# A change to a kernel

A Trainium2 kernel in raw Bass. Each change is traced through the code before it is run; then its result is given, and at the end why.

## The inputs

The reference program's inputs, by name, type and shape:

~~~text
x: float32 [8, 256, 512]
ctx_2048: float32 [8, 256, 512]
L0_xattn_encoding: float32 [2, 1, 1, 512, 16]
L0_xattn_Wq: float32 [256, 256]
L0_xattn_bq: float32 [256]
L0_xattn_Wk: float32 [256, 256]
L0_xattn_bk: float32 [256]
L0_xattn_Wv: float32 [256, 256]
L0_xattn_bv: float32 [256]
L0_xattn_Wm: float32 [256, 256]
L0_xattn_bm: float32 [256]
L0_ffn_gate_w: float32 [64, 512]
L0_ffn_gate_up_proj: float32 [64, 512, 384]
L0_ffn_down_proj: float32 [64, 192, 512]
L0_ffn_shared_gate_w: float32 [384, 512]
L0_ffn_shared_up_w: float32 [384, 512]
L0_ffn_shared_down_w: float32 [512, 384]
L1_xattn_Wq: float32 [256, 256]
L1_xattn_bq: float32 [256]
L1_xattn_Wk: float32 [256, 256]
L1_xattn_bk: float32 [256]
L1_xattn_Wv: float32 [256, 256]
L1_xattn_bv: float32 [256]
L1_xattn_Wo: float32 [256, 256]
L1_xattn_bo: float32 [256]
L1_ffn_w1: float32 [512, 512]
L1_ffn_w3: float32 [512, 512]
L1_ffn_w2: float32 [512, 512]
L1_ffn_wr: float32 [8, 512]
~~~

## The kernel

This version passes the check below. Parts that the changes do not touch are left out, as marked.

~~~python
from contextlib import ExitStack
import concourse.bass as bass
from concourse import mybir
F32 = mybir.dt.float32
F32R = mybir.dt.float32r
BF16 = mybir.dt.bfloat16
I32 = mybir.dt.int32
U32 = mybir.dt.uint32
ALU = mybir.AluOpType
ACT = mybir.ActivationFunctionType
AX = mybir.AxisListType
B, C, N = 8, 256, 512
CT = C // 128
TILES = B * CT
H, HD = 16, 16
MT = N // 128
QUAD = 4
QUADS = H // QUAD
PAIRS = H // 2
STEPS = QUADS * MT
LEAD = 2 * MT
BANKS = 3
PROBS = 3
# ... lines 24 to 31 left out
ROOT_BITS = float(0x5F3759DF)
E_N, TOP, CAP, I_N = 64, 6, 128, 192
SI = 2 * I_N
# ... lines 35 to 41 stand in the diff
    def __init__(self, engine, sem):
        self.engine, self.sem, self.base, self.n = engine, sem, 0, 0
    def __call__(self, instruction):
        self.n += 1
        instruction.then_inc(self.sem, 1)
        self.engine.wait_ge(self.sem, self.base + self.n)
def prepared(nc, mem):
    def on_pool(pool):
        pool.memset(mem["ident"][:], 0.0).then_inc(mem["made"], 1)
        pool.wait_ge(mem["made"], 1)
# ... lines 52 to 71 stand in the diff
            return ctx.enter_context(nc.sbuf_tensor(tag + name, shape, F32))
        self.nc, self.mem, self.tiles, self.first = nc, mem, tiles, mem["moment_runs"]
        mem["moment_runs"] += runs
        self.moment = sb("moment", [128, tiles, 2])
        self.var, self.err, self.rstd, self.minus = (
            sb(n, [128, tiles]) for n in ("var", "err", "rstd", "minus"))
    def mean_of(self, i):
        return self.moment[:, i, 0:1]
    def minus_mean_of(self, i):
        return self.minus[:, i:i + 1]
    def done(self, run):
        return MOMENT_OPS * (self.first + run + 1)
    def rstd_of(self, i):
        return self.rstd[:, i:i + 1] if isinstance(i, int) else self.rstd[:, bass.ds(i, 1)]
    def chain(self, dve, run, done):
        chain = Chain(dve, self.mem["moments_chain"])
        chain.base, chain.n = MOMENT_OPS * (self.first + run), done
        return chain
    def variances(self, dve, stats, run, some):
        chain = self.chain(dve, run, 0)
        for i in range(self.tiles)[some]:
            last = dve.bn_aggr(self.moment[:, i, :], stats[:, i, :])
        chain(last)
        chain(dve.tensor_scalar(self.minus[:, some], self.moment[:, some, 0], -1.0, None, ALU.mult))
        chain(dve.tensor_scalar(self.var[:, some], self.moment[:, some, 1], EPS, None, ALU.add))
    def reciprocals(self, dve, run, some):
        chain = self.chain(dve, run, 3)
        r, err, var = self.rstd[:, some], self.err[:, some], self.var[:, some]
        chain(dve.tensor_scalar(err.bitcast(I32), var.bitcast(I32), 1, None, ALU.logical_shift_right))
        chain(dve.tensor_scalar(r.bitcast(I32), err.bitcast(I32), -1.0, ROOT_BITS, ALU.mult, ALU.add))
        for _ in range(3):
            chain(dve.tensor_tensor(err, r, r, ALU.mult))
# ... lines 104 to 110 stand in the diff
        def sb(name, shape, dt):
            return ctx.enter_context(nc.sbuf_tensor(tag + name, shape, dt))
        def pb(name, shape, dt):
            return ctx.enter_context(nc.psum_tensor(tag + name, shape, dt))
        def sem(name):
            return ctx.enter_context(nc.semaphore(tag + name))
        qst = [sb(f"qst{p}", [128, PAIRS, N], F32R) for p in range(2)]
        kst = [sb(f"kst{p}", [128, PAIRS, N], F32R) for p in range(2)]
        probs = [sb(f"probs{n}", [128, QUAD, N], F32) for n in range(PROBS)]
        vz = [sb(f"vz{p}", [128, MT, H, 2 * HD], F32) for p in range(2)]
        wq, wk, wv, wo = (sb(n, [128, CT, C], F32) for n in ("wq", "wk", "wv", "wo"))
        biases = sb("biases", [128, 4, CT], F32)
        bo_all = sb("bo_all", [128, CT], F32)
# ... lines 124 to 142 left out
        st = pb("st", [128, BANKS, N], F32)
# ... lines 144 to 146 left out
        scr_u = nc.dram_tensor(tag + "scr_u", [2, H, 2 * HD, N], F32, kind="Internal").ap()
        scr_r = nc.dram_tensor(tag + "scr_r", [2, H, N], F32, kind="Internal").ap()
        keys_in, weights_in = sem("keys_in"), sem("weights_in")
        ones_set = sem("ones_set")
        ctx_in = [sem(f"ctx_in{p}") for p in range(2)]
# ... lines 152 to 157 stand in the diff
        vz_set = sem("vz_set")
        sc_made = sem("sc_made")
        max_set = sem("max_set")
# ... lines 161 to 175 left out
        key_dmas = 16 * 2
        turn_dmas = 16 * 5
        weight_dmas = 16 * 3
        STACK_DMAS = 16 * 6
# ... lines 180 to 191 stand in the diff
        sc_use, t_use, user_of = {}, {}, []
        for gs in range(B * STEPS):
            for j in range(QUAD):
# ... lines 195 to 204 left out
        def evacuated(name, b):
            if name == "bo":
                return bo_set, 1
            if name[0] == "v":
                return vz_set, 2 * b + int(name[1]) + 1
            if name[0] == "o":
                return x_set, 2 * b + int(name[1]) + 1
# ... lines 212 to 221 stand in the diff
                sp.dma_start(context[b % 2][:], dram["ctx"][b].rearrange("(t p) n -> p t n", p=128))\
                  .then_inc(ctx_in[b % 2], 16)
            def load_stacks(name, b):
                m, t, p = number(name, b), int(name[1]), b % 2
                sp.wait_ge(parts_set, m + 1)
                if b >= 2:
                    sp.wait_ge(st_made, QUAD * (STEPS * (b - 2) + STEPS // 2 * (t + 1)))
# ... lines 229 to 251 left out
            def load_values(b):
# ... lines 253 to 258 left out
                for t in range(CT):
                    sp.dma_start(att[:, t, :], scr_u[b % 2, 8 * t:8 * (t + 1), 0:HD, :]).then_inc(values_in, 16)
            def store_reciprocals(b):
                sp.wait_ge(rden_set, b + 1)
                if b >= 1:
                    sp.wait_ge(rfull_in, 32 * b)
                own(sp)
                sp.dma_start(scr_r[b % 2].rearrange("h (c f) -> h c f", f=64), rden[:]).then_inc(rden_stored, 16)
            def load_reciprocals(b):
                sp.wait_ge(rden_stored, 16 * (b + 1))
                if b >= 1:
                    sp.wait_ge(att_set, 2 * b)
                own(sp)
# ... lines 272 to 278 stand in the diff
            sp.dma_start(wq[:], dram["wq"]).then_inc(weights_in, 16)
            if rotary:
                sp.dma_start(sign[:], dram["sign"]).then_inc(turn_in, 16)
                for t, n in ((sin_t, 1), (cos_t, 0)):
                    for e in range(2):
                        sp.dma_start(t[64 * e:64 * (e + 1), :], dram["enc"][n].unsqueeze(1).broadcast_to([HD, 4, N]))\
                          .then_inc(turn_in, 16)
            for t, name in ((wv, "wv"), (wo, "wo")):
                sp.dma_start(t[:], dram[name]).then_inc(weights_in, 16)
            load_context(1)
# ... lines 289 to 295 stand in the diff
            load_stacks("k0", 1)
            def body(b):
                for s in range(STEPS):
                    quad, at = s // MT, s % MT
                    if s in LOADED and b + LOADED[s][1] < B:
# ... lines 301 to 305 left out
                        store_values(QUADS * b - 1)
                    if at == 2 and QUADS * b + quad + 1 < QUADS * B:
# ... lines 308 to 319 stand in the diff
            load_values(B - 1)
            store_reciprocals(B - 1)
            load_reciprocals(B - 1)
        @block.tensor
        def _(pe):
# ... lines 325 to 330 stand in the diff
                                       start=(c == 0 and t == 0), stop=(c == CT - 1), skip_group_check=True)
                    if c == CT - 1:
                        mm.then_inc(bo_made, 1)
                elif name[0] in "qk":
                    if c == 0 and name[0] == "q":
# ... lines 336 to 343 stand in the diff
                                   start=(c == 0), stop=(c == CT - 1))
                    if c == CT - 1:
                        mm.then_inc(qk_made, 1)
                elif name[0] == "v":
# ... lines 348 to 350 left out
                    for k in range(CT):
                        mm = pe.matmul(bank[:, C * c:C * (c + 1)], context[p][:, k, 128 * mt:128 * (mt + 1)],
                                       wv[:, k, :], start=(k == 0), stop=(k == CT - 1))
                    if c == 1:
                        mm.then_inc(v_made, 1)
                elif name[0] == "o":
# ... lines 357 to 359 left out
                    mm = pe.matmul(bank[:], wo[:, c, 128 * t:128 * (t + 1)], att[:, c, :],
                                   start=(c == 0), stop=(c == CT - 1))
                    if c == CT - 1:
                        mm.then_inc(o_made, 1)
            def plain_scores(gs, pair):
# ... lines 365 to 369 left out
                for e in range(2):
                    at = ROWS * e
                    ring_free(pe, sc_use[gs, 2 * pair + e])
                    pe.matmul(sc[:, sc_use[gs, 2 * pair + e] % BANKS, :],
                              qst[p][at:at + SCORE_K, i, 128 * nt:128 * (nt + 1)],
                              kst[p][at:at + SCORE_K, i, :], start=True, stop=True).then_inc(sc_made, 1)
# ... lines 376 to 392 left out
            def weigh(g):
                b, quad, mt = g // STEPS, g // MT % QUADS, g % MT
                q = g // MT
                pe.wait_ge(exp_set, QUAD * g + 4)
# ... lines 397 to 401 left out
                for j in range(QUAD):
                    mm = pe.matmul(o_ps[32 * j:32 * (j + 1), :], vz[b % 2][:, mt, QUAD * quad + j, :],
                                   probs[g % PROBS][:, j, :], start=(mt == 0), stop=(mt == MT - 1))
                mm.then_inc(pv_done, 1)
            banks = [misc, st[:, 0, :], st[:, 1, :], st[:, 2, :]]
            def first_half(n, c):
                if c == 0 and n >= len(banks):
                    pe.wait_ge(*evacuated(*FIRST[n - len(banks)]))
# ... lines 410 to 464 left out
        def _(act):
# ... lines 466 to 504 left out
            def exponentials(g, pair):
                for e in range(2):
                    n = QUAD * g + 2 * pair + e
                    act.wait_ge(st_made, n + 1)
                    if e == 0 and pair == 0 and g >= PROBS:
                        act.wait_ge(pv_done, g - PROBS + 1)
                    nc.scalar.activation(probs[g % PROBS][:, 2 * pair + e, :], st[:, n % BANKS, :], ACT.Exp,
                                         scale=scale).then_inc(exp_set, 1)
# ... lines 513 to 533 left out
        def _(dve):
# ... lines 535 to 551 left out
            def maximum(gs, j):
# ... lines 553 to 555 left out
                dve.wait_ge(sc_made, QUAD * gs + j + 1)
# ... lines 557 to 559 left out
            def cut_first(name):
                m = number(name, 0)
                shuffle_unit(name, 0)
                dve.wait_ge(qf_set, m + 1)
                q = qf[m][:]
                hi, lo = (halves[m][:, n, :] for n in range(2))
                if rotary:
                    dve.wait_ge(shuf_set, m + 1)
                    chain(dve.tensor_tensor(shuf[m][:], shuf[m][:], sin_t[:], ALU.mult))
                    chain(dve.tensor_tensor(q, q, cos_t[:], ALU.mult))
# ... lines 570 to 588 stand in the diff
                for j in range(QUAD):
# ... lines 590 to 595 stand in the diff
                    return
                name, b = unit
                if name in QK:
                    shuffle_unit(name, b)
                elif name[0] == "o":
                    t = int(name[1])
                    dve.wait_ge(o_made, 2 * b + t + 1)
                    dve.scalar_tensor_tensor(X[:, CT * b + t, :], misc[:], bo_all[:, t:t + 1], X[:, CT * b + t, :],
                                             ALU.add, ALU.add).then_inc(x_set, 1)
            def moments_of(b, t):
                dve.wait_ge(x_set, CT * b + t + 1)
# ... lines 607 to 613 left out
            def step(g):
                b, quad, at = g // STEPS, g // MT % QUADS, g % MT
                s, gs = g % STEPS, g + LEAD
                for j in range(QUAD):
                    if gs < B * STEPS:
                        maximum(gs, j)
                if at == 1:
# ... lines 621 to 634 stand in the diff
                    moments_of(b - 2, 1)
            for g in range(B * STEPS):
                step(g)
            moments_of(B - 2, 1)
            invert(B - 1)
# ... lines 640 to 644 left out
        def _(pool):
            chained = 0
            def rotate_and_cut(name, b):
# ... lines 648 to 651 left out
                if rotary:
# ... lines 653 to 658 left out
                    pool.tensor_tensor(q, q, sh, ALU.add).then_inc(pool_chain, 1)
# ... lines 660 to 667 left out
                pool.tensor_scalar(wide[:], q, SPLITTER, 0.0, ALU.mult, ALU.add).then_inc(pool_chain, 1)
# ... lines 669 to 672 left out
                pool.wait_ge(pool_chain, chained + 3)
                pool.tensor_tensor(lo, q, hi, ALU.subtract).then_inc(parts_set, 1)
# ... lines 675 to 681 stand in the diff
                    normal = pool.tensor_scalar(xn[:, t, :], X[:, i, :], norm.minus_mean_of(i), norm.rstd_of(i),
                                                ALU.add, ALU.mult)
# ... lines 684 to 702 stand in the diff
                        rotate_and_cut(CUT[s][0], b + CUT[s][1])
                    if s == SCALED and b >= 1:
                        scale_values(b - 1)
            def scale_values(b):
                for t in range(CT):
                    pool.wait_ge(values_in, 32 * (b + 1))
                    pool.wait_ge(rfull_in, 32 * (b + 1))
                    pool.tensor_tensor(att[:, t, :], att[:, t, :], rfull[:, t, :], ALU.mult).then_inc(att_set, 1)
            for b in range(B):
# ... lines 712 to 718 stand in the diff
        def sb(name, shape, dt):
            return ctx.enter_context(nc.sbuf_tensor("m0" + name, shape, dt))
        def pb(name, shape, dt):
            return ctx.enter_context(nc.psum_tensor("m0" + name, shape, dt))
        def sem(name):
            return ctx.enter_context(nc.semaphore("m0" + name))
# ... lines 725 to 734 left out
        before = sb("before", [128, 128], BF16)
# ... lines 736 to 747 left out
        kept = sb("kept", [128, E_N], F32)
        weight = sb("weight", [128, E_N], F32)
        slot = sb("slot", [128, E_N], F32)
        slots8 = sb("slots8", [128, 8], F32)
        dropped = sb("dropped", [128, 8], F32)
# ... lines 753 to 762 stand in the diff
        eo = [sb(f"eo{p}", [128, N], F32) for p in range(2)]
        tp = [pb(f"tp{p}", [128, KT, 128], F32) for p in range(2)]
        wide = [pb(f"wide{p}", [128, N], F32) for p in range(2)]
        logits, place = (pb(n, [128, N], F32)[:, 0:E_N] for n in ("logits", "place"))
        down = [pb(f"down{p}", [128, N], F32) for p in range(2)]
        weights_in = [sem(f"weights_in{n}") for n in range(2)]
        experts_in = [sem(f"experts_in{r}") for r in range(RING)]
# ... lines 770 to 772 left out
        wide_made, silu_set, hid_set = sem("wide_made"), sem("silu_set"), sem("hid_set")
        chosen_set, place_made, place_read = sem("chosen_set"), sem("place_made"), sem("place_read")
# ... lines 775 to 788 stand in the diff
        ROUTE_OPS = 21
        CONSTS = 9
        choices_f, tokens_f = choices[:].bitcast(F32), tokens[:].bitcast(F32)
# ... lines 792 to 801 left out
        def _(sp):
            for n, t, name in ((0, gate_w, "gate_w"), (0, sg_w, "shared_gate"), (1, su_w, "shared_up"),
                               (1, sd_w, "shared_down")):
                sp.dma_start(t[:], d[name]).then_inc(weights_in[n], 16)
            def load_expert(e, r):
                sp.dma_start(w1[r][:], d["gate_up"][e].rearrange("(p t) i -> p t i", t=KT)).then_inc(experts_in[r], 16)
                sp.dma_start(w2[r][:, 0, :], d["down"][e][0:128, :]).then_inc(experts_in[r], 16)
                sp.dma_start(w2[r][128 - REST:128, 1, :], d["down"][e][128:I_N, :]).then_inc(experts_in[r], 16)
            for r in range(RING):
                load_expert(r, r)
# ... lines 812 to 843 stand in the diff
                p = kt % 2
                pe.wait_ge(xl_set, t + 1)
                if not first:
                    pe.wait_ge(xT_set, t - 1)
                for k in range(KT):
                    mm = pe.transpose(tp[p][:, k, :], xl[kt % AHEAD][:, 128 * k:128 * (k + 1)], ident[:])
                mm.then_inc(turned, 1)
            def shared_down(t, kt, p):
                pe.wait_ge(hid_set, t + 1)
                if kt >= 1:
                    pe.wait_ge(added, t)
                for k in range(SI // 128):
                    mm = pe.matmul(down[p][:], hid[p][:, 128 * k:128 * (k + 1)], sd_w[:, k, :],
                                   start=(k == 0), stop=(k == SI // 128 - 1))
                mm.then_inc(down_made, 1)
            def tile(kt, t):
# ... lines 860 to 863 left out
                for k in range(KT):
                    mm = pe.matmul(logits, xT[p][:, k, :], gate_w[:, k, :], start=(k == 0), stop=(k == KT - 1))
                mm.then_inc(logits_made, 1)
                if kt > 0:
                    pe.wait_ge(hid_set, t)
                for n, w in enumerate((sg_w, su_w)):
                    if kt == 0 and n == 1:
                        pe.wait_ge(weights_in[1], 32)
                    for m in range(SI // 128):
                        for k in range(KT):
                            mm = pe.matmul(wide[n][:, 128 * m:128 * (m + 1)], w[:, k, 128 * m:128 * (m + 1)],
                                           xT[p][:, k, :], start=(k == 0), stop=(k == KT - 1))
                    mm.then_inc(wide_made, 1)
# ... lines 877 to 886 left out
            pe.wait_ge(weights_in[0], 32)
            pe.wait_ge(consts_set, CONSTS)
# ... lines 889 to 900 stand in the diff
                pe.wait_ge(hx_set, e + 1)
                if ke >= 2:
                    pe.wait_ge(eo_set, e - 1)
                pe.matmul(down[p][:], hx[p][:, 0, :], w2[r][:, 0, :], start=True, stop=False)
                pe.matmul(down[p][:], hx[p][:, 1, :], w2[r][:, 1, :], start=False, stop=True).then_inc(out_made, 1)
            def expert(e, ke, r):
                p = r % 2
                pe.wait_ge(experts_in[r], 48 // RING * (e - r) + 48)
                pe.wait_ge(gxT_set, e + 1)
                if ke >= 2:
                    pe.wait_ge(hx_set, e - 1)
                for m in range(2 * I_N // 128):
                    for k in range(KT):
                        mm = pe.matmul(wide[p][:, 128 * m:128 * (m + 1)], w1[r][:, k, 128 * m:128 * (m + 1)],
                                       gxT[p][:, k, :], start=(k == 0), stop=(k == KT - 1))
                mm.then_inc(both_made, 1)
                if ke < E_N - 1:
                    turn_tokens(e + 1, ke + 1, (r + 1) % RING)
                if ke > 0:
                    out_of(e - 1, ke - 1, (r - 1) % RING)
            pe.wait_ge(added, TILES + 1)
# ... lines 922 to 932 left out
        def _(act):
            def turned_out(t, p):
                act.wait_ge(turned, t + 1)
                nc.scalar.copy(xT[p][:], tp[p][:]).then_inc(xT_set, 1)
# ... lines 937 to 951 left out
            def tokens_out(e, ke, p):
                act.wait_ge(gx_turned, e + 1)
                if ke >= 2:
                    act.wait_ge(both_made, e - 1)
                nc.scalar.copy(gxT[p][:], tp[p][:]).then_inc(gxT_set, 1)
            def expert(e, ke, p):
                act.wait_ge(both_made, e + 1)
                if ke > 0:
                    act.wait_ge(hx_set, e)
                nc.scalar.activation(sg[:, 0, :], wide[p][:, 0:128], ACT.Silu).then_inc(sg_set, 1)
                nc.scalar.activation(sg[128 - REST:128, 1, :], wide[p][0:REST, 256:384], ACT.Silu).then_inc(sg_set, 1)
                if ke < E_N - 1:
                    tokens_out(e + 1, ke + 1, 1 - p)
# ... lines 965 to 973 left out
        def _(dve):
# ... lines 975 to 977 left out
            dve.sem_inc(added, 1)
# ... lines 979 to 985 left out
            def add_shared(t, p):
                dve.wait_ge(down_made, t + 1)
                dve.tensor_tensor(X[:, t, :], down[p][:], X[:, t, :], ALU.add).then_inc(added, 1)
            def tile(kt, t):
# ... lines 990 to 992 left out
                dve.tensor_reduce(nmax[:], logits, AX.X, ALU.max, negate=True).then_inc(nmax_set, 1)
# ... lines 994 to 1006 left out
                dve.tensor_tensor(so_far[1 - p][:], so_far[p][:], chosen[p][:], ALU.add).then_inc(chosen_set, 1)
# ... lines 1008 to 1018 left out
                dve.sem_inc(place_read, 1)
# ... lines 1020 to 1029 left out
                dve.tensor_reduce(choices_f[:, t, :, 1], matches[:], AX.X, ALU.add).then_inc(index_set, 1)
# ... lines 1031 to 1035 left out
            normalise(0, 0)
            over_tiles(dve, tile)
            add_shared(TILES - 1, 1)
# ... lines 1039 to 1045 stand in the diff
                dve.wait_ge(sg_set, 2 * e + 2)
                if ke >= 2:
                    dve.wait_ge(out_made, e - 1)
                dve.tensor_tensor(hx[p][:, 0, :], wide[p][:, 128:256], sg[:, 0, :], ALU.mult)
                rest = slice(128 - REST, 128)
                dve.tensor_tensor(hx[p][rest, 1, :], wide[p][rest, 256:384], sg[rest, 1, :], ALU.mult)\
                   .then_inc(hx_set, 1)
                if ke > 0:
                    expert_out(e - 1, ke - 1, 1 - p)
            dve.wait_ge(tokens_in, 16)
# ... lines 1056 to 1063 left out
        def _(pool):
# ... lines 1065 to 1068 left out
            pool.iota(first_slot_i[:], pattern=[[1, E_N]], base=1, channel_multiplier=0).then_inc(consts_set, 1)
            pool.memset(empty[:, :, 0], T_N).then_inc(consts_set, 1)
            pool.memset(empty[:, :, 1], 0).then_inc(consts_set, 1)
            pool.memset(nought[:], 0.0).then_inc(consts_set, 1)
            pool.iota(choices[:, :, :, 0], pattern=[[128, TILES], [0, TOP]], base=0, channel_multiplier=1)\
                .then_inc(consts_set, 1)
            for r in range(RING):
                last = pool.memset(w2[r][0:128 - REST, 1, :], 0.0)
            last.then_inc(consts_set, 1)
# ... lines 1078 to 1084 stand in the diff
                for k in range(TOP):
                    pool.indirect_dma_start(out=table, out_offset=bass.IndirectOffsetOnAxis(
# ... lines 1087 to 1116 stand in the diff
    with ExitStack() as ctx:
        def sb(name, shape, dt):
            return ctx.enter_context(nc.sbuf_tensor("m1" + name, shape, dt))
        def pb(name, shape, dt):
            return ctx.enter_context(nc.psum_tensor("m1" + name, shape, dt))
        def sem(name):
            return ctx.enter_context(nc.semaphore("m1" + name))
# ... lines 1124 to 1136 left out
        tp = [pb(f"tp{p}", [128, KT, 128], F32) for p in range(2)]
        first = [pb(f"first{p}", [128, KT, 128], F32) for p in range(2)]
# ... lines 1139 to 1141 left out
        weights_in = [sem(f"weights_in{n}") for n in range(2)]
# ... lines 1143 to 1150 left out
        def own(engine):
            engine.sem_inc(mem["passed"], 1)
        norm = Moments(nc, ctx, "m1", mem, TILES, 1)
# ... lines 1154 to 1164 left out
        def _(sp):
            for n, t, name in ((0, wr, "wr"), (0, w1, "w1"), (1, w3, "w3"), (1, w2, "w2")):
                sp.dma_start(t[:], d[name]).then_inc(weights_in[n], 16)
# ... lines 1168 to 1171 left out
            sp.dma_start(out[0].rearrange("(t p) n -> p t n", p=128), X[:, 0:CT, :]).then_inc(x_out, 16)
            sp.wait_ge(x_out, 16 * B)
        @block.tensor
        def _(pe):
            def turn(t, kt, p):
# ... lines 1177 to 1179 left out
                for k in range(KT):
                    mm = pe.transpose(tp[p][:, k, :], xl[p][:, 128 * k:128 * (k + 1)], ident[:])
# ... lines 1182 to 1189 left out
            def gather(t, p, start, stop):
                pe.wait_ge(h2_set, t + 1)
                pe.wait_ge(gates_set, t + 1)
                pe.matmul(acc[:], gates[p][:], h2[p][:], start=start, stop=stop).then_inc(gathered, 1)
# ... lines 1194 to 1237 left out
        def _(act):
# ... lines 1239 to 1248 left out
            def tile(kt, t):
# ... lines 1250 to 1256 left out
                nc.scalar.activation(h1[p][:], first[p][:], ACT.Silu).then_inc(h1_set, 1)
# ... lines 1258 to 1270 left out
        def _(dve):
# ... lines 1272 to 1279 left out
            def tile(kt, t):
# ... lines 1281 to 1283 left out
                dve.tensor_reduce(nmax[:], small[:, 0:R_N], AX.X, ALU.max, negate=True).then_inc(nmax_set, 1)
# ... lines 1285 to 1312 left out
            chain(dve.tensor_tensor(X[0:R_N, 0, :], acc[:], X[0:R_N, 0, :], ALU.add))
def program(nc, d, out):
    with ExitStack() as ctx:
        X = ctx.enter_context(nc.sbuf_tensor("X", [128, TILES, N], F32))
# ... lines 1317 to 1323 stand in the diff
            mem[name] = ctx.enter_context(nc.semaphore(name))
# ... lines 1325 to 1334 stand in the diff
    a = {k: np.asarray(v) for k, v in inputs.items()}
    def tiles(w):
        return np.ascontiguousarray(w.reshape(-1, 128, w.shape[1]).transpose(1, 0, 2))
    def by_head(w):
        return w.reshape(HD, H, *w.shape[1:]).swapaxes(0, 1).reshape(w.shape)
# ... lines 1340 to 1342 left out
    for layer, last, order in (("L0", "m", by_head), ("L1", "o", lambda w: w)):
# ... lines 1344 to 1376 left out
~~~

## The check

Each version is built for the chip and then run in the instruction-level simulator with its race detector on. The run must end, and the outputs must be finite and agree with the reference within bounds. A version can fail by a data race, a semaphore race, a deadlock, NaN or inf, wrong values, a read of memory that it has not written, or a refusal by the build. The simulator fills memory that was never written with NaN and refuses most reads of bytes that still belong to an earlier tile.

## Change 1, to the kernel above

~~~diff
--- before.py
+++ after.py
@@ -35,7 +35,8 @@
 SLOTS = E_N * CAP
 KT = N // 128
 AHEAD = 4
-RING = 4
+RING = 8
+GATHERED = 4
 REST = I_N - 128
 T_N = TILES * 128
 class Chain:
@@ -52,20 +53,57 @@
         pool.affine_select(out=mem["ident"][:], in_=mem["ident"][:], compare_op=ALU.not_equal, fill=1.0, base=0,
                            pattern=[[-1, 128]], channel_multiplier=1).then_inc(mem["made"], 1)
     return on_pool
-def loading(nc, ctx, tag, X, mem, x):
-    x_in = [ctx.enter_context(nc.semaphore(f"{tag}x_in{n}")) for n in range(B // 2)]
-    stats_chain = ctx.enter_context(nc.semaphore(f"{tag}stats_chain"))
-    def on_sync(sp, batches):
+class Loaded:
+    runs = 2
+    def __init__(self, nc, ctx, X, mem, x):
+        self.X, self.mem, self.x = X, mem, x
+        self.x_in = [ctx.enter_context(nc.semaphore(f"x_in{n}")) for n in range(B // 2)]
+    def run_of(self, b):
+        return int(b >= 2)
+    def on_sync(self, sp, batches):
         for b in batches:
-            sp.dma_start(X[:, CT * b:CT * (b + 1), :], x[b].rearrange("(t p) n -> p t n", p=128))\
-              .then_inc(x_in[b // 2], 16)
-    def on_vector(dve, n):
-        dve.wait_ge(x_in[n], 32)
+            sp.dma_start(self.X[:, CT * b:CT * (b + 1), :], self.x[b].rearrange("(t p) n -> p t n", p=128))\
+              .then_inc(self.x_in[b // 2], 16)
+    def stats_on_vector(self, dve, n):
+        dve.wait_ge(self.x_in[n], 32)
         for i in range(2 * CT * n, 2 * CT * (n + 1)):
-            last = dve.bn_stats(mem["stats"][:, i, :], X[:, i, :])
-        last.then_inc(stats_chain, 1)
-        dve.wait_ge(stats_chain, n + 1)
-    return on_sync, on_vector
+            last = dve.bn_stats(self.mem["stats"][:, i, :], self.X[:, i, :])
+        return last
+class Collected:
+    runs = B
+    def __init__(self, nc, ctx, X, mem):
+        self.X, self.mem = X, mem
+        self.rows_in = [[ctx.enter_context(nc.semaphore(f"rows_in{p}{t}")) for t in range(CT)] for p in range(2)]
+        self.rows_added = ctx.enter_context(nc.semaphore("rows_added"))
+    def run_of(self, b):
+        return b
+    def offset(self, i, k):
+        return bass.IndirectOffsetOnAxis(self.mem["index"][:, i, k:k + 1].bitcast(U32), 0)
+    def first_on_pool(self, pool, buffers):
+        for t in range(CT):
+            for k in range(TOP):
+                pool.indirect_dma_start(out=buffers[TOP * t + k], out_offset=None, in_=self.mem["expert_rows"],
+                                        in_offset=self.offset(t, k)).then_inc(self.rows_in[0][t], 16)
+    def round_on_pool(self, pool, b, k):
+        for t in range(CT):
+            rows_in = self.rows_in[b % 2][t]
+            if TOP * (b // 2) + k:
+                pool.wait_ge(rows_in, 16 * (TOP * (b // 2) + k))
+            pool.sem_inc(self.mem["passed"], 1)
+            pool.indirect_dma_start(out=self.X[:, CT * b + t, :], out_offset=None, in_=self.mem["expert_rows"],
+                                    in_offset=self.offset(CT * b + t, k), compute_op=ALU.add).then_inc(rows_in, 16)
+    def first_on_vector(self, dve, buffers):
+        for t in range(CT):
+            dve.wait_ge(self.rows_in[0][t], 16 * TOP)
+            for k in range(TOP):
+                dve.tensor_tensor(self.X[:, t, :], self.X[:, t, :], buffers[TOP * t + k], ALU.add)\
+                   .then_inc(self.rows_added, 1)
+                dve.wait_ge(self.rows_added, TOP * t + k + 1)
+    def stats_on_vector(self, dve, b):
+        for t in range(CT):
+            dve.wait_ge(self.rows_in[b % 2][t], 16 * TOP * (b // 2 + 1))
+            last = dve.bn_stats(self.mem["stats"][:, CT * b + t, :], self.X[:, CT * b + t, :])
+        return last
 class Moments:
     def __init__(self, nc, ctx, tag, mem, tiles, runs):
         def sb(name, shape):
@@ -104,7 +142,7 @@
             chain(dve.scalar_tensor_tensor(err, err, -0.5, var, ALU.mult, ALU.mult))
             chain(dve.scalar_tensor_tensor(r, err, 1.5, r, ALU.add, ALU.mult))
         assert chain.n == MOMENT_OPS, chain.n
-def attention(nc, tag, dram, X, mem, scale, rows, start_on_pool=None):
+def attention(nc, tag, dram, X, mem, scale, rows, collected, start_on_pool=None):
     rotary = "enc" in dram
     ident = mem["ident"]
     with ExitStack() as ctx:
@@ -152,6 +190,7 @@
         xn_set = sem("xn_set")
         bo_made, qk_made, v_made, o_made, t_made = (sem(n + "_made") for n in ("bo", "qk", "v", "o", "t"))
         bo_set = sem("bo_set")
+        stats_chain = sem("stats_chain")
         qf_set = sem("qf_set")
         parts_set = sem("parts_set")
         stacks_in = {"k": sem("k_in"), "q": sem("q_in")}
@@ -180,12 +219,15 @@
         UNITS = ((("k1", 1), ("q1", 1)), (("v0", 1), ("v1", 1)), (("k0", 2), ("q0", 2)), (("o0", -1), ("o1", -1)))
         CUT = {2: ("k1", 1), 6: ("q1", 1), 10: ("k0", 2), 12: ("q0", 2)}
         LOADED = {6: ("k1", 1), 10: ("q1", 1), 14: ("k0", 2), 0: ("q0", 1)}
-        SCALED, NORMALISED = 8, 5
+        SCALED, NORMALISED = 6, 5
+        ROUNDS = (1, 3, 4, 7, 9, 11)
         OF_ROWS = {"k": (0, 1, 0), "q": (0, 0, 1)}
         def unit_of(b, quad, second):
             name, ahead = UNITS[quad][second]
             return (name, b + ahead) if 0 <= b + ahead < B else None
-        FIRST = [("k0", 0), ("q0", 0), ("bo", 0), ("v0", 0), ("v1", 0), ("k1", 0), ("q1", 0), ("k0", 1), ("q0", 1)]
+        FIRST = [("k0", 0), ("bo", 0), ("v0", 0), ("v1", 0)]
+        FIRST.insert(4 if collected else 1, ("q0", 0))
+        FIRST += [("k1", 0), ("q1", 0), ("k0", 1), ("q0", 1)]
         O_QUAD = 3
         def number(name, b):
             return 4 * b + QK.index(name)
@@ -212,10 +254,12 @@
             return qf_set, number(name, b) + 1
         def own(engine):
             engine.sem_inc(mem["passed"], 1)
-        norm = Moments(nc, ctx, tag, mem, TILES, 2)
-        first, rest_of = slice(0, 2 * CT), slice(2 * CT, TILES)
-        rows_on_sync, rows_on_vector = rows
+        norm = Moments(nc, ctx, tag, mem, TILES, rows.runs)
         block = ctx.enter_context(nc.Block())
+        def ones_beside(engine):
+            for p in range(2):
+                engine.memset(vz[p][:, :, :, HD:2 * HD], 1.0).then_inc(ones_set, 1)
+                engine.memset(kst[p][:].bitcast(F32), 1.0).then_inc(ones_set, 1)
         @block.sync
         def _(sp):
             def load_context(b):
@@ -272,7 +316,8 @@
                 for t in range(CT):
                     sp.dma_start(rfull[:, t, :], scr_r[b % 2, 8 * t:8 * (t + 1)].unsqueeze(1)
                                  .broadcast_to([8, HD, N])).then_inc(rfull_in, 16)
-            rows_on_sync(sp, range(2))
+            if not collected:
+                rows.on_sync(sp, range(2))
             load_context(0)
             for t, name in ((wk, "wk"), (biases, "biases")):
                 sp.dma_start(t[:], dram[name]).then_inc(keys_in, 16)
@@ -289,7 +334,8 @@
             sp.wait_ge(ones_set, 4)
             load_stacks("k0", 0)
             load_stacks("q0", 0)
-            rows_on_sync(sp, range(2, B))
+            if not collected:
+                rows.on_sync(sp, range(2, B))
             for name in ("k1", "q1"):
                 load_stacks(name, 0)
             store_row_max(0)
@@ -308,12 +354,12 @@
                         store_row_max(QUADS * b + quad + 1)
                     if s == 3 and b >= 1:
                         load_values(b - 1)
+                    if s == 3 and b >= 1:
+                        store_reciprocals(b - 1)
                     if s == 4 and b >= 1:
-                        store_reciprocals(b - 1)
+                        load_reciprocals(b - 1)
                     if s in (5, 9, 13):
                         store_values(QUADS * b + quad - 1)
-                    if s == 6 and b >= 1:
-                        load_reciprocals(b - 1)
             for b in range(B):
                 body(b)
             store_values(QUADS * B - 1)
@@ -325,6 +371,8 @@
             pe.wait_ge(mem["made"], 2)
             def product(name, b, bank, c):
                 p = b % 2
+                if b == 0 and c == 0:
+                    pe.wait_ge(*((keys_in, key_dmas) if name[0] == "k" else (weights_in, weight_dmas)))
                 if name == "bo":
                     for t in range(CT):
                         mm = pe.matmul(bank[:, t:t + 1], wo[:, c, 128 * t:128 * (t + 1)], biases[:, 2, c:c + 1],
@@ -336,8 +384,6 @@
                         pe.wait_ge(xn_set, b + 1)
                     elif c == 0:
                         pe.wait_ge(ctx_in[p], 16 * (b // 2 + 1))
-                    if b == 0 and c == 0:
-                        pe.wait_ge(*((keys_in, key_dmas) if name[0] == "k" else (weights_in, weight_dmas)))
                     w, src = (wq, xn) if name[0] == "q" else (wk, context[p])
                     t = int(name[1])
                     mm = pe.matmul(bank[:], w[:, c, 128 * t:128 * (t + 1)], src[:, c, :],
@@ -570,19 +616,33 @@
                     chain(dve.tensor_tensor(q, q, shuf[m][:], ALU.add))
                 chain(dve.tensor_scalar(hi.bitcast(I32), q.bitcast(I32), HALF_BITS, None, ALU.bitwise_and))
                 dve.tensor_tensor(lo, q, hi, ALU.subtract).then_inc(parts_set, 1)
-            rows_on_vector(dve, 0)
-            norm.variances(dve, mem["stats"], 0, first)
-            norm.reciprocals(dve, 0, first)
+            stats_chained = Chain(dve, stats_chain)
+            def moments_of_run(run, tiles):
+                norm.variances(dve, mem["stats"], run, tiles)
+                norm.reciprocals(dve, run, tiles)
+            def moments_of_batch(b):
+                stats_chained(rows.stats_on_vector(dve, b))
+                moments_of_run(b, slice(CT * b, CT * (b + 1)))
+            if collected:
+                ones_beside(dve)
+                cut_first("k0")
+                rows.first_on_vector(dve, [probs[n][:, j, :] for n in range(PROBS) for j in range(QUAD)])
+                moments_of_batch(0)
+            else:
+                stats_chained(rows.stats_on_vector(dve, 0))
+                moments_of_run(0, slice(0, 2 * CT))
             normalise_first()
             if rotary:
                 dve.wait_ge(turn_in, turn_dmas)
                 chain(dve.tensor_scalar(sin_t[:], sin_t[:], sign[:], None, ALU.mult))
                 dve.sem_inc(sin_set, 1)
-            cut_first("k0")
+            if not collected:
+                cut_first("k0")
             cut_first("q0")
             dve.wait_ge(bo_made, 1)
             dve.wait_ge(keys_in, key_dmas)
-            dve.tensor_tensor(bo_all[:], st[:, 1, 0:CT], biases[:, 3, :], ALU.add).then_inc(bo_set, 1)
+            dve.tensor_tensor(bo_all[:], st[:, FIRST.index(("bo", 0)) - 1, 0:CT], biases[:, 3, :], ALU.add)\
+                   .then_inc(bo_set, 1)
             for name in ("k1", "q1"):
                 shuffle_unit(name, 0)
             for gs in range(LEAD):
@@ -590,6 +650,8 @@
                     maximum(gs, j)
                 if gs == MT + 1:
                     shuffle_unit("k0", 1)
+                    if collected:
+                        moments_of_batch(1)
             shuffle_unit("q0", 1)
             def unit_out(unit):
                 if unit is None:
@@ -621,14 +683,14 @@
                     unit_out(unit_of(b, quad, 0))
                 if at == 3:
                     unit_out(unit_of(b, quad, 1))
-                if s == 3 and b >= 1:
+                if s == 2 and b >= 1:
                     invert(b - 1)
-                if g < B // 2 - 1:
-                    rows_on_vector(dve, g + 1)
-                if g == 3:
-                    norm.variances(dve, mem["stats"], 1, rest_of)
-                if g == 5:
-                    norm.reciprocals(dve, 1, rest_of)
+                if collected and s == 4 and b + 2 < B:
+                    moments_of_batch(b + 2)
+                if not collected and g < B // 2 - 1:
+                    stats_chained(rows.stats_on_vector(dve, g + 1))
+                if not collected and g == 3:
+                    moments_of_run(1, slice(2 * CT, TILES))
                 if b >= 1 and quad == O_QUAD and at == 2:
                     moments_of(b - 1, 0)
                 if b >= 2 and s == 0:
@@ -675,7 +737,7 @@
                 chained += 3
             def normalise(b):
                 pool.wait_ge(qf_set, number("q1", b - 1) + 1)
-                pool.wait_ge(mem["moments_chain"], norm.done(b // 2 > 0))
+                pool.wait_ge(mem["moments_chain"], norm.done(rows.run_of(b)))
                 own(pool)
                 for t in range(CT):
                     i = CT * b + t
@@ -684,19 +746,29 @@
                 normal.then_inc(xn_set, 1)
             if start_on_pool:
                 start_on_pool(pool)
-            for p in range(2):
-                pool.memset(vz[p][:, :, :, HD:2 * HD], 1.0).then_inc(ones_set, 1)
-                pool.memset(kst[p][:].bitcast(F32), 1.0).then_inc(ones_set, 1)
+            if collected:
+                rows.first_on_pool(pool, [probs[n][:, j, :] for n in range(PROBS) for j in range(QUAD)])
+            else:
+                ones_beside(pool)
             if rotary:
                 pool.wait_ge(turn_in, turn_dmas)
                 pool.wait_ge(sin_set, 1)
-            for name in ("k1", "q1"):
+            for n, name in enumerate(("k1", "q1")):
+                if collected:
+                    for k in range(3 * n, 3 * (n + 1)):
+                        rows.round_on_pool(pool, 1, k)
                 rotate_and_cut(name, 0)
             normalise(1)
-            for name in ("k0", "q0"):
+            for n, name in enumerate(("k0", "q0")):
+                if collected:
+                    rows.round_on_pool(pool, 2, n)
                 rotate_and_cut(name, 1)
             def body(b):
                 for s in range(STEPS):
+                    if collected and b == 0 and s < TOP - 2:
+                        rows.round_on_pool(pool, 2, s + 2)
+                    if collected and s in ROUNDS and b + 3 < B:
+                        rows.round_on_pool(pool, b + 3, ROUNDS.index(s))
                     if s == NORMALISED and b + 2 < B:
                         normalise(b + 2)
                     if s in CUT and b + CUT[s][1] < B and (b or s):
@@ -712,7 +784,7 @@
                 body(b)
             scale_values(B - 1)
 def mixture(nc, d, X, mem):
-    ident, sums = mem["ident"], mem["sums"]
+    ident, index, expert_rows = mem["ident"], mem["index"], mem["expert_rows"]
     table = nc.dram_tensor("table", [SLOTS, 2], I32, kind="Internal").ap()
     token_rows = nc.dram_tensor("token_rows", [T_N + 1, N], F32, kind="Internal").ap()
     with ExitStack() as ctx:
@@ -753,10 +825,9 @@
         matches = sb("matches", [128, TOP, E_N], F32)
         empty = sb("empty", [128, E_N, 2], I32)
         nought = sb("nought", [1, N], F32)
-        index = sb("index", [128, TILES, 8], I32)
         choices = sb("choices", [128, TILES, TOP, 2], I32)
         tokens = sb("tokens", [128, E_N, 2], I32)
-        gx = [sb(f"gx{r}", [128, N], F32) for r in range(RING)]
+        gx = [sb(f"gx{r}", [128, N], F32) for r in range(GATHERED)]
         gxT = [sb(f"gxT{p}", [128, KT, 128], F32) for p in range(2)]
         sg = sb("sg", [128, 2, 128], F32)
         hx = [sb(f"hx{p}", [128, 2, 128], F32) for p in range(2)]
@@ -775,14 +846,13 @@
         down_made, added = sem("down_made"), sem("added")
         index_set = sem("index_set")
         xl_stored = [sem(f"xl_stored{n}") for n in range(AHEAD)]
-        x_stored, table_clear, scattered, tokens_in = (
-            sem(n) for n in ("x_stored", "table_clear", "scattered", "tokens_in"))
+        table_clear, scattered, tokens_in = (sem(n) for n in ("table_clear", "scattered", "tokens_in"))
         route_chain = sem("route_chain")
-        gx_in = [sem(f"gx_in{r}") for r in range(RING)]
+        gx_in = [sem(f"gx_in{r}") for r in range(GATHERED)]
         gx_turned, gxT_set = sem("gx_turned"), sem("gxT_set")
         both_made, sg_set, hx_set = sem("both_made"), sem("sg_set"), sem("hx_set")
         out_made, eo_set = sem("out_made"), sem("eo_set")
-        rows_added = sem("rows_added")
+        eo_stored = [sem(f"eo_stored{p}") for p in range(2)]
         def own(engine):
             engine.sem_inc(mem["passed"], 1)
         norm = Moments(nc, ctx, "m0", mem, TILES, 1)
@@ -812,32 +882,31 @@
             sp.wait_ge(consts_set, CONSTS)
             sp.dma_start(table.rearrange("(c e) j -> c e j", e=E_N), empty[:]).then_inc(table_clear, 16)
             sp.dma_start(token_rows[T_N:T_N + 1, :], nought[:]).then_inc(table_clear, 16)
+            sp.dma_start(expert_rows[SLOTS:SLOTS + 1, :], nought[:]).then_inc(table_clear, 16)
             def rows_of(tensor, t):
                 return tensor[128 * t:128 * (t + 1), :] if isinstance(t, int) else tensor[bass.ds(128 * t, 128), :]
-            def store_sums(t):
-                sp.wait_ge(added, t + 2)
-                own(sp)
-                sp.dma_start(rows_of(sums, t), X[:, t, :] if isinstance(t, int) else X[:, bass.ds(t, 1), :])\
-                  .then_inc(x_stored, 16)
             def tile(kt, t):
                 n = kt % AHEAD
                 sp.wait_ge(xl_set, t + 1)
                 own(sp)
                 sp.dma_start(rows_of(token_rows, t), xl[n][:]).then_inc(xl_stored[n], 16)
-                if kt > 0:
-                    store_sums(t - 1)
             over_tiles(sp, tile)
-            store_sums(TILES - 1)
             sp.wait_ge(scattered, 16 * TOP * TILES)
             sp.dma_start(tokens[:], table.rearrange("(c e) j -> c e j", e=E_N)).then_inc(tokens_in, 16)
-            def expert(e, r):
-                sp.wait_ge(out_made, e + 1)
+            slots = expert_rows[0:SLOTS, :].rearrange("(c e) n -> c e n", e=E_N)
+            def store_expert(e, r):
+                sp.wait_ge(eo_set, e + 1)
                 own(sp)
-                load_expert(e + RING, r)
+                sp.dma_start(slots[:, e, :] if isinstance(e, int) else slots[:, bass.ds(e, 1), :], eo[r % 2][:])\
+                  .then_inc(eo_stored[r % 2], 16)
             with sp.Fori(0, E_N // RING - 1) as i:
                 for r in range(RING):
-                    expert(RING * i + r, r)
-            sp.wait_ge(rows_added, 16 * E_N)
+                    store_expert(RING * i + r, r)
+                    load_expert(RING * i + r + RING, r)
+            for r in range(RING):
+                store_expert(E_N - RING + r, r)
+            for p in range(2):
+                sp.wait_ge(eo_stored[p], 16 * E_N // 2)
         @block.tensor
         def _(pe):
             def turn(t, kt, first):
@@ -889,12 +958,12 @@
             over_tiles(pe, tile)
             shared_down(TILES - 1, TILES - 1, 1)
             def turn_tokens(e, ke, r):
-                p = r % 2
-                pe.wait_ge(gx_in[r], 16 // RING * (e - r) + 16)
+                p, g = r % 2, r % GATHERED
+                pe.wait_ge(gx_in[g], 16 // GATHERED * (e - g) + 16)
                 if ke >= 2:
                     pe.wait_ge(gxT_set, e - 1)
                 for k in range(KT):
-                    mm = pe.transpose(tp[p][:, k, :], gx[r][:].rearrange("c (h t) -> c t h", t=KT)[:, k, :], ident[:])
+                    mm = pe.transpose(tp[p][:, k, :], gx[g][:].rearrange("c (h t) -> c t h", t=KT)[:, k, :], ident[:])
                 mm.then_inc(gx_turned, 1)
             def out_of(e, ke, r):
                 p = r % 2
@@ -1039,7 +1108,7 @@
             def expert_out(e, ke, p):
                 dve.wait_ge(out_made, e + 1)
                 if ke >= 2:
-                    dve.wait_ge(rows_added, 16 * (e - 1))
+                    dve.wait_ge(eo_stored[p], 16 // 2 * (e - p))
                 weight_of = tokens_f[:, e, 1:2] if isinstance(e, int) else tokens_f[:, bass.ds(e, 1), 1]
                 dve.tensor_scalar(eo[p][:], down[p][:], weight_of, None, ALU.mult).then_inc(eo_set, 1)
             def expert(e, ke, p):
@@ -1078,7 +1147,7 @@
             for p in range(2):
                 last = pool.memset(hx[p][0:128 - REST, 1, :], 0.0)
             last.then_inc(consts_set, 1)
-            pool.wait_ge(table_clear, 32)
+            pool.wait_ge(table_clear, 48)
             for t in range(TILES):
                 pool.wait_ge(index_set, t + 1)
                 own(pool)
@@ -1087,30 +1156,17 @@
                         index[:, t, k:k + 1].bitcast(U32), 0), in_=choices[:, t, k, :], in_offset=None,
                         bounds_check=SLOTS - 1, oob_is_err=False).then_inc(scattered, 16)
             def gather(e):
-                if e >= RING:
-                    pool.wait_ge(gx_turned, e - RING + 1)
+                if e >= GATHERED:
+                    pool.wait_ge(gx_turned, e - GATHERED + 1)
                     own(pool)
-                pool.indirect_dma_start(out=gx[e % RING][:], out_offset=None, in_=token_rows,
+                pool.indirect_dma_start(out=gx[e % GATHERED][:], out_offset=None, in_=token_rows,
                                         in_offset=bass.IndirectOffsetOnAxis(tokens[:, e, 0:1].bitcast(U32), 0))\
-                    .then_inc(gx_in[e % RING], 16)
-            def add_rows(e):
-                pool.wait_ge(eo_set, e + 1)
-                if e > 0:
-                    pool.wait_ge(rows_added, 16 * e)
-                own(pool)
-                pool.indirect_dma_start(out=sums, out_offset=bass.IndirectOffsetOnAxis(
-                    tokens[:, e, 0:1].bitcast(U32), 0), in_=eo[e % 2][:], in_offset=None,
-                    bounds_check=T_N - 1, oob_is_err=False, compute_op=ALU.add).then_inc(rows_added, 16)
+                    .then_inc(gx_in[e % GATHERED], 16)
             pool.wait_ge(tokens_in, 16)
             for n in range(AHEAD):
                 pool.wait_ge(xl_stored[n], 16 * TILES // AHEAD)
-            for e in range(RING):
+            for e in range(E_N):
                 gather(e)
-            pool.wait_ge(x_stored, 16 * TILES)
-            for e in range(E_N):
-                if e + RING < E_N:
-                    gather(e + RING)
-                add_rows(e)
 R_N, R_TOP = 8, 2
 def routed_sum(nc, d, X, mem, out):
     ident = mem["ident"]
@@ -1317,7 +1373,8 @@
         mem = {
             "ident": ctx.enter_context(nc.sbuf_tensor("ident", [128, 128], F32)),
             "stats": ctx.enter_context(nc.sbuf_tensor("stats", [128, TILES, 6], F32)),
-            "sums": nc.dram_tensor("sums", [T_N, N], F32, kind="Internal").ap(),
+            "index": ctx.enter_context(nc.sbuf_tensor("index", [128, TILES, 8], I32)),
+            "expert_rows": nc.dram_tensor("expert_rows", [SLOTS + 1, N], F32, kind="Internal").ap(),
             "moment_runs": 0,
         }
         for name in ("passed", "moments_chain", "made"):
@@ -1325,10 +1382,9 @@
         layers = [{k: d[f"{layer}_{k}"] for k in ("wq", "wk", "wv", "wo", "biases")} | {"ctx": d["ctx_2048"]}
                   for layer in ("L0", "L1")]
         attention(nc, "a0", layers[0] | {"enc": d["enc"], "sign": d["sign"]}, X, mem, 0.25,
-                  loading(nc, ctx, "a0", X, mem, d["x"]), prepared(nc, mem))
+                  Loaded(nc, ctx, X, mem, d["x"]), False, prepared(nc, mem))
         mixture(nc, d, X, mem)
-        attention(nc, "a1", layers[1], X, mem, 0.25,
-                  loading(nc, ctx, "a1", X, mem, mem["sums"].rearrange("(b r) n -> b r n", r=C)))
+        attention(nc, "a1", layers[1], X, mem, 0.25, Collected(nc, ctx, X, mem), True)
         routed_sum(nc, d, X, mem, out)
 def laid_out(inputs):
     import numpy as np
~~~

### Trace

**Step 1. Hunks in order.**
- `RING` 4 to 8, new `GATHERED = 4`. Touches w1, w2, experts_in, gx, gx_in.
- `loading` becomes `Loaded`. New `Collected`: semaphores rows_in[p][t] and rows_added, indirect gathers from `expert_rows` into X.
- `attention` takes `collected`; `stats_chain` becomes local.
- `SCALED` 8 to 6, `ROUNDS` added, `FIRST` reordered when collected.
- `Moments` gets `rows.runs`; `ones_beside` is factored out.
- Sync: row loads conditional; reciprocal stores and loads at s 3 and 4.
- Tensor: the weight wait moves to the top of `product`.
- Vector: moments per batch, `bo_all` bank by index, `invert` at s 2.
- Pool: gather rounds interleaved.
- Mixture: sums, x_stored and the accumulating scatter go; eo is stored to `expert_rows`; eo_stored[2] is added; table_clear waits 48.
- `program`: index and expert_rows go to `mem`.

**Step 2. Do ring counts survive RING = 8?** `48 // RING * (e - r) + 48` is 6(e-r)+48: e=0 gives 48, e=8 gives 96, e=63 (r=7) gives 384. Each trip loads three DMAs of 16, so each wait asks for the full sum. For gx, `16 // GATHERED * (e - g) + 16` with g = r%4: e=4 gives 32, e=63 (g=3) gives 256, the 16th gather. The loads run 7 trips, e 8 to 63; stores cover 0..55, then 56..63.

**Step 3. May w1[r] be overwritten while read?** `store_expert` waits `eo_set, e + 1` before `load_expert(... + RING, r)`. eo_set e+1 follows `dve.wait_ge(out_made, e + 1)`, which follows the last matmul on w2[r]; matmuls complete in program order, so w1[r] is read too. The wait on the sync queue closes it.

**Step 4. Is eo protected against its own store?** `dve.wait_ge(eo_stored[p], 16 // 2 * (e - p))`: e=2 asks 16, e=3 (p=1) asks 16, e=63 asks 496. Stores of one parity up to e-2 number (e-p)/2, so the count matches. Expert e leaves before e+2 needs it, and a store waits only for an earlier eo_set; no cycle. The final waits ask 512 on each parity, 32 stores of 16, so every row has landed before the block ends.

**Step 5. Are all rows of `expert_rows` written under the index that reads them?** `slots` views row c*64+e as (c, e), the same view as `table`, and each store writes 128 values of c. 64 stores fill 8192 rows. Row SLOTS gets `nought`, covered by `table_clear, 48`. Empty slots hold token T_N and weight 0, which yields zero.

**Step 6. Which index does a dropped choice carry?** 2048 tokens times 6 choices over 64 experts averages 192, above CAP 128, so drops must occur. The scatter into `table` has `bounds_check=SLOTS - 1`; the new gather passes none, so a dropped index must be exactly SLOTS. The lines that compute `dropped` and `index` are left out. The zero row at SLOTS fits that value, but no printed line settles it.

**Step 7. Does X hold the residual?** `add_shared` writes `X[:, t, :]` as down plus X, formerly copied into sums. Gathers now add routed rows onto that same X, so the sum is unchanged.

**Step 8. First gathers.** Twelve DMAs go to probs buffers; PROBS*QUAD = 12 = TOP*CT. Each rows_in[0][t] reaches 96 and the vector queue waits `16 * TOP`, the full sum, so partial increments cannot pass it. probs is next written by `exponentials`, after st_made, which needs q0 stacks, which need xn, made after `first_on_vector` on the same queue. Whether `halves` or `qf` alias probs stands in left-out lines.

**Step 9. Later rounds.** b=1: k=0 has no wait, k=1 waits 16, k=5 waits 80. b=2: k=0 waits 96, k=5 waits 176. b=7: k=5 waits 16*23=368. The Trainium skill's DMA page warns that overlapping accumulates to one destination lose writes; each round here waits for the previous full count, so none overlap. The statistics wait 16*6*(b//2+1): 96, 96, 192, up to 384. Batch 2's last round issues at s=3 of body 0 and its moments come at s=4; batch 7's rounds are in body 4, its moments in body 5.

**Step 10. Can Pool and Vector lock?** `moments_of_batch(1)` at gs=5 waits for rounds issued before the q1 cut. Pool needs for k1 the `cut_first("q0")` that Vector issues ahead of that loop. `normalise(1)` waits run 1, produced there. At b, s=5, `normalise(b+2)` waits Vector's s=4, whose gathers were issued earlier. Pool's s=2 cut needs Vector's s=2 unit. All edges point backwards.

**Step 11. Moment counts.** Each run does 3 + 2 + 9 = 14 operations; bases follow `self.first + run`, and runs 0 to 7 come in order. For `Loaded`, `run_of` is 0 or 1, and g==3 finishes run 1 after the fourth statistics at g=2.

**Step 12. Reciprocals earlier.** Vector inverts b-1 at s=2; sync loads values at s=3, then waits `rden_set`. Could sync be stuck before s=3? Its s=2 row maximum is for quad 1, whose maxima were taken eight steps earlier. Last-quad evacuation appears to precede s=2, though its lines are left out. Pool's scaling at s=6 follows the load at s=4.

**Step 13. FIRST reordered.** Collected: k0 misc, bo st0, v0 st1, v1 st2, q0 fifth. `FIRST.index(("bo", 0)) - 1` is 0, the right bank; uncollected it is 1, as formerly hard-coded. If banks go round, k1 reuses st0 after bo_set. bo now waits `weights_in` itself, 48, for wo. Vector does `cut_first("k0")` before needing q0; relative order of k0, q0, k1, q1 is kept for qf_set. Evacuation loops on the activation engine are left out.

**Step 14. Space and operands.** Ring growth is 4*(6+4) = 40 KiB in the mixture, and index adds 512 bytes to attention; neither total can be formed. Vector memsets of vz and kst give the same four ones_set increments. Accumulate and indirect DMAs issue from Pool, where the Trainium skill's DMA page places them.

**Step 15. Weighing.** No printed line yields a failure. The riskiest new access is the gather with `compute_op=ALU.add` into X: its rounds are ordered among themselves by `pool.wait_ge(rows_in, ...)`, its range rests on the unseen index value. Next come the unseen evacuation order and the space total. The forecast is a pass.

Verdict before the run: it passes the check (chance of passing: 75 in 100).

### Result

The version passed the check. It also gave the right result on a Trainium2 chip.

## Why change 1 passed

A near version failed with a data race:

~~~text
RaceCondition: Single-core race (core 0)
READ(a1wo) without proper synchronization with prior op WRITE(a1wo) that updates a1weights_in to 48, but this READ only waited on a1weights_in >= 0. The prior op is SDMA packets on HWDGE queue of SP (qSPDynamicHW) engines 0,1,2,3,4,5,6,7,8,9,10,11,12,13,14,15 (#671 on engine 0).
Prior Instruction I-11123 :  SP DMACopy out=[dt.float32@a1wo_set:[[512, 128], [1, 512]]] in=[dt.float32@in_L1_wo_set:[[512, 128], [1, 512]]] queue=qSPDynamicHW mode=Copy oob_is_err=True cce_op=AluOpType.bypass single_packet=False ant_dge_precooked=True  update:S[a1weights_in]+=16
[cut]
~~~

From that version to this one:

~~~diff
--- before.py
+++ after.py
@@ -372,4 +372,6 @@
             def product(name, b, bank, c):
                 p = b % 2
+                if b == 0 and c == 0:
+                    pe.wait_ge(*((keys_in, key_dmas) if name[0] == "k" else (weights_in, weight_dmas)))
                 if name == "bo":
                     for t in range(CT):
@@ -383,6 +385,4 @@
                     elif c == 0:
                         pe.wait_ge(ctx_in[p], 16 * (b // 2 + 1))
-                    if b == 0 and c == 0:
-                        pe.wait_ge(*((keys_in, key_dmas) if name[0] == "k" else (weights_in, weight_dmas)))
                     w, src = (wq, xn) if name[0] == "q" else (wk, context[p])
                     t = int(name[1])
~~~

The fragile place is the matmul for `"bo"` in the collected layer, which reads `wo`. Before the change `FIRST` ran k0, q0, bo. The wait inside the `"qk"` branch of `product` made q0 wait for `weights_in` at `weight_dmas`, 48, so that wait also covered bo, which followed on the same queue.

With `FIRST.insert(4 if collected else 1, ("q0", 0))` the collected order is k0, bo, v0, v1, q0. Only k0 comes before bo, and it waits for `ctx_in` and `keys_in`, not for `weights_in`. The line that keeps the version right is the wait moved to the top of `product`, under `if b == 0 and c == 0:`. It runs for every name, and for bo it picks `weights_in`, 48.

The near version still has that wait inside the `"qk"` branch. Its message fits exactly: `READ(a1wo)` "only waited on a1weights_in >= 0", while the DMA of `wo` brings the semaphore to 48, as the third load of 16. Layer a1 is the collected one. In a0 q0 still comes second, which protects bo.

The deciding rule comes from the message and the DMA page: a read of DMA'd data must be ordered after the completion of its load, here by a wait for the full completion count.

The trace in hindsight. The forecast was right. Step 13 decided it: "bo now waits `weights_in` itself, 48, for wo". Step 15 ranked the gather into X as riskiest and did not name this access.

Step 10 is false in "Pool's s=2 cut needs Vector's s=2 unit": the first unit of a quad goes out under `if at == 1:`, so it is s=1, and the edge still points backwards.

Step 12 is false in "taken eight steps earlier" counted from s=2: with `gs = g + LEAD`, 8, quad 1's steps 4 to 7 were handled at the previous body's steps 12 to 15, six to three steps before.

Steps 6, 8, 12, 13 and 14 left doubts on unseen lines: the dropped index, aliasing of `probs`, evacuation order and space. The pass settles them for this version.

To carry over. When a change reorders the first products on a queue, list for each product which wait covers each operand it reads. A wait placed inside one branch may have protected a later reader only through the old order.
